# A change to a kernel

A Trainium2 kernel in raw Bass. Each change is traced through the code before it is run; then its result is given, and at the end why.

## The inputs

From the reference program:

~~~python
kernel_name = 'mk_xattn_ffn_d2_seqx_r8_52d185'
~~~

The reference program's inputs, by name, type and shape:

~~~text
x: float32 [4, 256, 256]
ctx_512: float32 [4, 256, 64]
mask_SxS2_bk1: bool [256, 256]
mask_BxS2_bf0: bool [4, 256]
L0_xattn_Wq: float32 [2048, 256]
L0_xattn_w_kc_q: float32 [16, 128, 192]
L0_xattn_w_kc_kv: float32 [16, 128, 64]
L0_xattn_W_qr: float32 [16, 192, 64]
L0_xattn_W_kr: float32 [16, 64, 64]
L0_xattn_Wo: float32 [256, 2048]
L0_ffn_w_fc: float32 [1024, 256]
L0_ffn_w_proj: float32 [256, 1024]
L1_xattn_Wq: float32 [64, 64]
L1_xattn_bq: float32 [64]
L1_xattn_Wk: float32 [64, 64]
L1_xattn_bk: float32 [64]
L1_ffn_w_router: float32 [256]
L1_ffn_b_router: float32 []
L1_ffn_norm1_w: float32 [256]
L1_ffn_wv: float32 [256, 256]
L1_ffn_bv: float32 [256]
L1_ffn_wo: float32 [256, 256]
L1_ffn_norm2_w: float32 [256]
L1_ffn_w_gate: float32 [256, 704]
L1_ffn_w_up: float32 [256, 704]
L1_ffn_w_down: float32 [704, 256]
~~~

## The kernel

This version passes the check below. Parts that the changes do not touch are left out, as marked.

~~~python
from contextlib import ExitStack
import concourse.bass as bass
from concourse import mybir
ALU = mybir.AluOpType
ACT = mybir.ActivationFunctionType
AX = mybir.AxisListType.X
F32 = mybir.dt.float32
F32R = mybir.dt.float32r
BF16 = mybir.dt.bfloat16
U16 = mybir.dt.uint16
U8 = mybir.dt.uint8
FP8 = mybir.dt.float8e4
ABSMAX = bass.bass_isa.ReduceOp.absmax
P = 128
B, S, D = 4, 256, 256
# ... lines 16 to 18 left out
H, K, DC, DCQ, R = 16, 128, 64, 192, 64
PAIRS = H // 2
RT = 2 * DCQ // P
CH = 512
# ... lines 23 to 45 left out
QSTEPS = 2 * RT
ALLQ = PAIRS * QSTEPS
GROUPS = 2 * PAIRS
SCALE_ROUND = GROUPS - 4
QUIET = GROUPS - 2
OWN_FIRST = (1, QUIET - 1, QUIET)
def folds_at(g):
    p = g // 2 + 2
    if p >= PAIRS:
        return (None, None)
    return ((p, 0), None) if g % 2 == 0 else ((p, 1), (p, 2))
def late_fold_at(g):
    p = (g + 1) // 2
    return p if g % 2 and 2 <= p < PAIRS else None
# ... lines 60 to 76 left out
B_SQ = B_CQ + RT * S
CB = B_SQ + RT * S
M_N1, M_N2, M_BV, M_BQ, M_BK, M_BR = 0, 2, 4, 6, 7, 8
CM = 9
def build(nc, x, ctx_t, ctx_n, blob, const_a, const_b, wq1_t, wk1_t, attn_mask, key_mask,
          w_fc_t, w_proj_t, small, w_router, wv_t, wo, w_gate, w_up, w_down, out):
    with ExitStack() as ctx:
        def sb(name, shape, dt=F32):
            return ctx.enter_context(nc.sbuf_tensor(name, shape, dt))
        def sem(name):
            return ctx.enter_context(nc.semaphore(name))
# ... lines 88 to 106 left out
        stats = sb("stats", [P, NT, 6])
        mv = sb("mv", [P, NT, 2])
        c_ve = sb("c_ve", [P, NT])
        c_y = sb("c_y", [P, NT])
        c_t = sb("c_t", [P, NT])
        c_q = sb("c_q", [P, NT])
        c_y1 = sb("c_y1", [P, NT])
        rstd = sb("rstd", [P, NT])
        r1 = sb("r1", [P, NT])
        r2 = sb("r2", [P, NT])
        ssq = sb("ssq", [P, NT])
        score = sb("score", [P, NT])
        c_m = sb("c_m", [P, NT])
        c_r = sb("c_r", [P, NT])
        routed = sb("routed", [P, NT], mybir.dt.uint32)
        minus_half = sb("minus_half", [P, NT])
        pad = sb("pad", [P, P])[:]
        ones = sb("ones", [P, P])[:]
        wcol = sb("wcol", [P, 1])
        wdiag = sb("wdiag", [P, 2])
        ws = sb("ws", [P, 2])
        wsi = sb("wsi", [P, 2])
        wsi20 = sb("wsi20", [P, 2])
        spread = sb("spread", [P, 3, NT])
        negmean = sb("negmean", [P, NT])
        xscale = sb("xscale", [P, NT])
        xshift = sb("xshift", [P, NT])
        cast = sb("cast", [P, 4])
        zmax = sb("zmax", [P, 2 * FT0])
        sc = sb("sc", [P, 16])
        wd = sb("wd", [P, FT1, D])
        wd_high = sb("wd_high", [P, FT1, D], F32R)
        wd_rest = sb("wd_rest", [P, FT1, D], F32R)
        with ExitStack() as loop_only:
            def part(name, shape, dt=F32R):
                return loop_only.enter_context(nc.sbuf_tensor(name, shape, dt))
            cT = part("cT", [P, PAIRS, TOK], F32)
            wkvo = part("wkvo", [P, PAIRS, D], F32)
            prob += [part(f"prob_{i}", [P, 2, S], F32) for i in range(1, PROBS - 1)]
            probT = [part(f"probT_{i}", [P, 2, S], F32) for i in range(2)]
            kva = part("kva", [P, NT, DC], F32)
            xnT = [part(f"xnT{i}", [P, DK, TOK]) for i in range(2)]
            w1 = [[part(f"w1_{j}_{i}", [P, DK, 2 * DCQ]) for i in range(2)] for j in range(2)]
            wqk = [part(f"wqk_{j}", [P, 2 * P], F32) for j in range(2)]
            uT = [part(f"uT_{j}", [P, CH], F32) for j in range(2)]
# ... lines 152 to 157 stand in the diff
        wgu_high = sb("wgu_high", [P, DK, 2 * FF1], F32R)
        wgu_rest = sb("wgu_rest", [P, DK, 2 * FF1], F32R)
        tail_all = sb("tail_all", [P, 2 * 2 * RT * CH])
        qk1 = sb("qk1", [P, NT, S])
        mbias = sb("mbias", [P, NT, S])
        wr = sb("wr", [P, D])
        with ExitStack() as attention_only:
            def early(name, shape, dt=F32):
                return attention_only.enter_context(nc.sbuf_tensor(name, shape, dt))
            relu = early("relu", [P, FT0, TOK])
            wvs = early("wvs", [P, DK, D])
            wos = early("wos", [P, DK, D])
            ctx1 = early("ctx1", [HK1, TOK])
            proj1 = early("proj1", [HK1, 2, TOK])
            mA = early("mA", [P, 2, S], U8)
            mK = early("mK", [P, B, S], U8)
            wqk1 = early("wqk1", [HK1, 2, HK1])
        weights_only.close()
        gated_hi = sb("gated_hi", [P, FT1, CH], F32R)
        gated_lo = sb("gated_lo", [P, FT1, CH], F32R)
        tail_hi = sb("tail_hi", [P, DK, CH], F32R)
        tail_lo = sb("tail_lo", [P, DK, CH], F32R)
        tailT = sb("tailT", [P, DK, TOK])
        h_rows = sb("h_rows", [P, NT, D])
        at_rows = sb("at_rows", [P, NT, D])
        tails = [tail_all[:, i * 2 * RT * CH:(i + 1) * 2 * RT * CH].rearrange("p (a r s) -> p a r s", a=2, r=RT)
                 for i in range(2)]
        wst = xn[:].rearrange("p t d -> p (t d)")
        wst2 = ctxT[:].rearrange("p a t -> p (a t)")
        t16 = tail_all[:].bitcast(BF16)
        h8_top = t16[:, 0:FT0 * TOK].rearrange("p (f t) -> p f t", f=FT0)
        h8_base = tail_all[:].bitcast(FP8)[:, 2 * FT0 * TOK:3 * FT0 * TOK].rearrange("p (f t) -> p f t", f=FT0)
        x8_base, x8_above, x8_below = (w.rearrange("p (t d) -> p t d", t=NT)
                                       for w in (tail_all[:].bitcast(FP8)[:, 2 * FT0 * TOK:2 * FT0 * TOK + NT * D],
                                                 bf_m[:, 0, :].bitcast(FP8), bf_m[:, 1, :].bitcast(FP8)))
        x8T = t16[:, FT0 * TOK + NT * D:FT0 * TOK + NT * D + DK * TOK].rearrange("p (k t) -> p k t", k=DK)
        h8_half = [w[:, 0:TOK].rearrange("p (f s) -> p f s", f=FT0)
                   for w in (bf_m[:, 0, :].bitcast(FP8), bf_m[:, 1, :].bitcast(FP8), prob[0][:, 0, :].bitcast(FP8))]
        wg = blobs[:, 0:DK * FF1].rearrange("p (a b) -> p a b", a=DK)
        wu = blobs[:, DK * FF1:2 * DK * FF1].rearrange("p (a b) -> p a b", a=DK)
        wvo = cb[:, 0:DK * D].rearrange("p (a b) -> p a b", a=DK)
        bvo = cb[:, DK * D:(DK + 1) * D]
        bvb = cb[:, (DK + 1) * D:(DK + 1) * D + DK * P].rearrange("p (a b) -> p a b", a=DK)
        bank = [ctx.enter_context(nc.psum_tensor(f"bank{i}", [P, 512], F32)) for i in range(8)]
        pq, pu = [bank[0], bank[4], bank[7]], bank[2]
        pS, pV, last_pV = [bank[i] for i in SCORE_BANK], bank[4], [bank[1], bank[3]]
        def fold_bank(f, i):
            if f < 2:
                return bank[i] if f == 0 and i < 3 else bank[7]
            return pu if i < 3 else pq[0]
        d_x, d_ca, d_cb, d_ctx, d_small, d_mask = (sem(n) for n in
                                                    ("d_x", "d_ca", "d_cb", "d_ctx", "d_small", "d_mask"))
        d_router, d_x2 = sem("d_router"), sem("d_x2")
        d_id, d_first, shift_ready = sem("d_id"), sem("d_first"), sem("shift_ready")
        ones_ready = sem("ones_ready")
        d_blob = [sem(f"d_blob{i}") for i in range(NBLOB)]
        d_wqk1, d_fc, d_pr, d_ffn1, d_wvo, d_out = (sem(n) for n in
                                                    ("d_wqk1", "d_fc", "d_pr", "d_ffn1", "d_wvo", "d_out"))
        dve_step, pool_step = sem("dve_step"), sem("pool_step")
        variance_ready, power_ready = sem("variance_ready"), sem("power_ready")
        ident16_ready = sem("ident16_ready")
        norm_ready, gate_done = sem("norm_ready"), sem("gate_done")
        turned = sem("turned")
        turned_copied = sem("turned_copied")
        qk_ready, qk_copied = sem("qk_ready"), sem("qk_copied")
        kv_turned, kv_ready, kva_ready = (sem(n) for n in ("kv_turned", "kv_ready", "kva_ready"))
# ... lines 224 to 229 stand in the diff
        ctx1_here, q_ready = sem("ctx1_here"), sem("q_ready")
        u_ready, u_copied = sem("u_ready"), sem("u_copied")
        scores_ready, max_ready, probs_ready = sem("scores_ready"), sem("max_ready"), sem("probs_ready")
        probsT_ready, probsT_copied = sem("probsT_ready"), sem("probsT_copied")
        sum_turned, normed, pv_ready, cT_copied = sem("sum_turned"), sem("normed"), sem("pv_ready"), sem("cT_copied")
        attn_ready, x1_ready = sem("attn_ready"), sem("x1_ready")
        wmax_ready, wmax_turned, wdiag_ready = sem("wmax_ready"), sem("wmax_turned"), sem("wdiag_ready")
        wmax_here, wscale_ready, wcast_ready, w8_ready = (sem(n) for n in
                                                         ("wmax_here", "wscale_ready", "wcast_ready", "w8_ready"))
        pad_ready, turned_max, cast_ready = sem("pad_ready"), sem("turned_max"), sem("cast_ready")
        everywhere = sem("everywhere")
        inv_ready, v_ready, x8_ready = sem("inv_ready"), sem("v_ready"), sem("x8_ready")
        x8T_ready, x8T_copied = sem("x8T_ready"), sem("x8T_copied")
        z_ready, z_copied = sem("z_ready"), sem("z_copied")
        hscale_ready = sem("hscale_ready")
        half_ready, top_ready, h8_ready = sem("half_ready"), sem("top_ready"), sem("h8_ready")
        z2_ready = sem("z2_ready")
        mlp_ready, x2_ready = sem("mlp_ready"), sem("x2_ready")
        mbias_ready = sem("mbias_ready")
        gated_ready, soft_ready, x3_ready = sem("gated_ready"), sem("soft_ready"), sem("x3_ready")
        vo_ready, vo_copied = sem("vo_ready"), sem("vo_copied")
        bvb_ready, d_gate, mask_scaled = sem("bvb_ready"), sem("d_gate"), sem("mask_scaled")
        wgu_rounded, wgu_low = sem("wgu_rounded"), sem("wgu_low")
        tail_high, tail_low = sem("tail_high"), sem("tail_low")
        res_ready, h_ready, ssq_ready = sem("res_ready"), sem("h_ready"), sem("ssq_ready")
        h2_ready = sem("h2_ready")
        gate_ready, silu_ready, act_ready = sem("gate_ready"), sem("silu_ready"), sem("act_ready")
        down_ready, y_ready, base_ready = sem("down_ready"), sem("y_ready"), sem("base_ready")
        base_added, shifted_ready = sem("base_added"), sem("shifted_ready")
        v_first, shift3_ready = sem("v_first"), sem("shift3_ready")
        gated_high, gated_low = sem("gated_high"), sem("gated_low")
        wd_rounded, wd_low, down_taken = sem("wd_rounded"), sem("wd_low"), sem("down_taken")
        ident = ca[:, A_ID:A_ID + P]
        cosq = cb[:, B_CQ:B_CQ + RT * S].rearrange("p (r s) -> p r s", r=RT)
        sinq = cb[:, B_SQ:B_SQ + RT * S].rearrange("p (r s) -> p r s", r=RT)
        def w_view(f, start, n, parts=2):
            return wb[f % NBLOB][:, start:start + parts * n].rearrange("p (h n) -> p h n", h=parts)
        def w1_parts_of(w, i, folded):
            heads = folded[:, 0:2 * DCQ].rearrange("p (h u n) -> p h u n", h=2, u=2)
            shared = w[:, i, 2 * P:3 * P].rearrange("p (u h n) -> p h u n", u=2, h=2)
            return ((w[:, i, 0:2 * P].rearrange("p (h u n) -> p h u n", h=2, u=2), heads[:, :, :, 0:DC]),
                    (shared, heads[:, :, :, DC:HALF]))
        def w8_piece(j):
            half, lo = j // (W8_PIECES // 2), j % (W8_PIECES // 2) * PIECE
            dst = (wfc8, wpr8)[half][:].rearrange("p a b -> p (a b)")
            return half, (wst, wst2)[half][:, lo:lo + PIECE], dst[:, lo:lo + PIECE], \
                bf_m[:].rearrange("p a t -> p (a t)")[:, j % 4 * PIECE:(j % 4 + 1) * PIECE]
        def q_bank(m):
            return bank[Q_BANK[m]] if m < QSTEPS else pq[m % RT]
        def rots(n):
            return rot_low[n % 2][:], rot_up[:], rot_z[n % 2][:]
# ... lines 281 to 308 left out
        def _(sp):
# ... lines 310 to 326 left out
            for f in range(NBLOB, PAIRS):
# ... lines 328 to 334 left out
            sp.wait_ge(outer_ready, PAIRS)
# ... lines 336 to 353 left out
        def _(pool):
# ... lines 355 to 367 left out
            def join(n, r):
                pool.wait_ge(rot_ready, RT * n + r + 1)
                low, up, rz = rots(n)
                if r == 2:
                    pool.tensor_tensor(rz[:, 0, :], rz[:, 0, :], rz[:, 1, :], ALU.add).then_inc(joined, 1)
                else:
                    pool.tensor_tensor(low[:, r, :], low[:, r, :], up[:, r, :], ALU.add).then_inc(joined, 1)
# ... lines 375 to 403 left out
            for g in range(GROUPS):
# ... lines 405 to 409 left out
                if n < GROUPS:
                    for r in range(RT):
# ... lines 412 to 433 left out
            for b in range(2, B):
                ins = mask_rows(b)
            ins.then_inc(mbias_ready, 1)
            for n, i in enumerate(GATE_ROUNDS):
                w, cols = wgu_parts[i]
                pool.wait_ge(wgu_rounded, n + 1)
                pool.tensor_tensor(wgu_rest[:, :, cols], w, wgu_high[:, :, cols].bitcast(F32), ALU.subtract)\
                    .then_inc(wgu_low, 1)
            def powers(n, gr, a, o):
                lo, hi = gr * NT // 2, (gr + 1) * NT // 2
                power(n, a[:, lo:hi], minus_half[:, lo:hi], o[:, lo:hi])
            def shifted_tiles(gr):
                pool.wait_ge(vo_copied, 3)
                for t in range(gr * NT // 2, (gr + 1) * NT // 2):
                    pool.wait_ge(norm_ready, NT + t + 1)
                    pool.tensor_tensor(atbuf(t), xn[:, t, :], bvo, ALU.add).then_inc(shifted_ready, 1)
            powers(4, 0, c_ve, c_y)
            powers(5, 0, c_ve, c_y)
            powers(6, 0, c_q, c_y1)
            shifted_tiles(0)
            powers(7, 0, c_ve, c_y)
            powers(8, 1, c_ve, c_y)
            powers(9, 1, c_ve, c_y)
            powers(10, 1, c_q, c_y1)
            shifted_tiles(1)
            powers(11, 1, c_ve, c_y)
            pool.wait_ge(norm_ready, 2 * NT)
            pool.wait_ge(h2_ready, NT)
            for gr in range(2):
                lo, hi = gr * NT // 2, (gr + 1) * NT // 2
                pool.tensor_tensor(qk1[:, lo:hi, :], xs[:, lo:hi, :], xn[:, lo:hi, :], ALU.add).then_inc(base_ready, 1)
        @block.scalar
        def _(act):
            def turned_copy(first, dst, done, parts):
                for n, i in enumerate(parts):
                    act.wait_ge(turned, first + n + 1)
                    act.copy(dst[:, i % 2, (i // 2) * CH:(i // 2 + 1) * CH], bank[4 + i][:]).then_inc(done, 1)
            def fold_copy(f, i):
                pW = fold_bank(f, i)
                if i < PREPS:
                    act.wait_ge(prep_ready, PREPS * f + i + 1)
                else:
                    act.wait_ge(outer_ready, f + 1)
                if i < 2:
                    for to, src in w1_parts_of(w1[f % 2][0], i, pW):
                        ins = act.copy(to, src)
# ... lines 480 to 485 stand in the diff
            fold_copy(0, 1)
            turned_copy(0, xnT[0], turned_high, (0, 1))
            act.wait_ge(shift_ready, 1)
            for t in range(4, NT):
                act.activation(xn[:, t, :], xs[:, t, :], ACT.Identity, bias=negmean[:, t:t + 1],
                               scale=rstd[:, t:t + 1]).then_inc(norm_ready, 1)
            fold_copy(0, 2)
            turned_copy(2, xnT[0], turned_high, (2, 3))
            def u_copy(n):
                act.wait_ge(u_ready, 2 * (n + 1))
                if n >= 2:
                    act.wait_ge(scores_ready, UNITS * (n - 1))
                act.copy(uT[n % 2][:], pu[:]).then_inc(u_copied, 1)
            fold_copy(0, 3)
            fold_copy(1, 0)
            for i in range(2):
                act.wait_ge(kv_turned, i + 1)
                act.copy(ktmp[:, i * CH:(i + 1) * CH], bank[i][:]).then_inc(kv_ready, 1)
            fold_copy(1, 1)
            u_copy(0)
            fold_copy(1, 2)
            fold_copy(1, 3)
            def exponentials(n):
                act.wait_ge(max_ready, n + 1)
                if n >= PROBS:
                    act.wait_ge(probsT_ready, n - PROBS + 1)
                elif n == PROBS - 1:
                    act.wait_ge(kva_ready, 1)
                for st in range(2):
                    ins = act.activation(prob[n % PROBS][:, st, :], pS[n % UNITS][:, st * S:(st + 1) * S], ACT.Exp,
                                         bias=negmax[:, n % UNITS, st:st + 1],
                                         accum_out=rsum[:, n % PROBS, st:st + 1])
                ins.then_inc(probs_ready, 1)
            def turned_probs(n):
                act.wait_ge(probsT_ready, n + 1)
                if n >= UNITS:
                    act.wait_ge(pv_ready, n // UNITS)
                act.copy(probT[n % UNITS][:].rearrange("p a s -> p (a s)"), pS[n % UNITS][:]).then_inc(probsT_copied, 1)
            def context_copy(g):
                act.wait_ge(pv_ready, g + 1)
                act.copy(cT[:, g // 2, g % 2 * CH:(g % 2 + 1) * CH], pV[:]).then_inc(cT_copied, 1)
            def last_context_copy(a):
                act.wait_ge(pv_ready, GROUPS + a)
                at = CH + a * S
                act.copy(cT[:, PAIRS - 1, at:at + S], last_pV[a][:, 0:S]).then_inc(cT_copied, 1)
            def wd_round(i):
                act.wait_ge(d_ffn1, 32)
                p, k = wd_parts[i]
                act.copy(wd_high[p, k, :], wd[p, k, :]).then_inc(wd_rounded, 1)
            def w8_cast(j):
                half, src, _, step = w8_piece(j)
                act.wait_ge(wscale_ready, 1)
                if j >= 4:
# ... lines 539 to 550 stand in the diff
                exponentials(n + 3)
                u_copy(g + 1)
                turned_probs(n)
                turned_probs(n + 1)
                first, second = folds_at(g)
                if first is not None:
                    fold_copy(*first)
                turned_probs(n + 2)
                turned_probs(n + 3)
                if second is not None:
                    fold_copy(*second)
                if g in WD_ROUNDS:
# ... lines 563 to 568 stand in the diff
            exponentials(n + 2)
            u_copy(QUIET + 1)
            turned_probs(n)
            exponentials(n + 3)
            w8_cast(1)
            turned_probs(n + 1)
            w8_cast(2)
            turned_probs(n + 2)
            w8_cast(3)
            turned_probs(n + 3)
            for j in range(4, W8_PIECES):
                w8_cast(j)
            n = UNITS * (QUIET + 1)
            context_copy(QUIET)
            exponentials(n)
            exponentials(n + 1)
            exponentials(n + 2)
            turned_probs(n)
            exponentials(n + 3)
            turned_probs(n + 1)
            turned_probs(n + 2)
            turned_probs(n + 3)
            last_context_copy(0)
            last_context_copy(1)
            def round_gate(i):
                act.wait_ge(d_gate, 32)
                w, cols = wgu_parts[i]
                act.copy(wgu_high[:, :, cols], w).then_inc(wgu_rounded, 1)
            def qk_copy(b):
                act.wait_ge(qk_ready, 4 + b + 1)
                act.activation(qk1[:, 2 * b:2 * b + 2, :].rearrange("p a s -> p (a s)"), bank[QK_BANK[b]][:], ACT.Copy,
                               scale=float(HK1) ** -0.5).then_inc(qk_copied, 1)
            def x8T_copies(c):
                act.wait_ge(x8T_ready, c + 1)
                for k in range(DK):
                    act.copy(x8T[:, k, c * CH:(c + 1) * CH],
                             bank[4 + 2 * c + k][:]).then_inc(x8T_copied, 1)
            def z_square(n):
                c, ft = n // FT0, n % FT0
                act.wait_ge(z_copied, n + 1)
                r = relu[:, ft, c * CH:(c + 1) * CH]
                act.activation(r, r, ACT.Square).then_inc(z2_ready, 1)
            act.wait_ge(d_mask, 32)
            for b in range(2, B):
                act.activation(mbias[:, 2 * b:2 * b + 2, :], mA[:], ACT.Copy, scale=MASKED).then_inc(mask_scaled, 1)
            act.wait_ge(d_small, 16)
            for i in range(2):
                for c in range(2):
                    n = 2 * i + c
                    act.wait_ge(qk_ready, n + 1)
                    act.activation(proj1[:, i, c * CH:(c + 1) * CH], bank[4 + n][0:HK1, :], ACT.Identity,
# ... lines 620 to 635 left out
            act.copy(bvo, vo_bank(2)).then_inc(vo_copied, 1)
# ... lines 637 to 692 left out
            def high_part(n):
# ... lines 694 to 697 left out
                act.copy(gated_hi[0:rows_of(ft), ft, :], gatedT(ft)).then_inc(gated_high, 1)
# ... lines 699 to 730 left out
        def _(dve):
# ... lines 732 to 749 left out
            def normalise(t):
                return dve.tensor_scalar(xn[:, t, :], xs[:, t, :], mv[:, t, 0:1], rstd[:, t:t + 1],
                                         ALU.subtract, ALU.mult)
            def w1_low(f, i):
                dve.wait_ge(w1_high, 2 * f + i + 1)
                for (to, src), (high, _) in zip(w1_parts_of(w1[f % 2][1], i, fold_bank(f, i)),
                                                w1_parts_of(w1[f % 2][0], i, fold_bank(f, i))):
                    ins = dve.tensor_tensor(to, src, high.bitcast(F32), ALU.subtract)
                ins.then_inc(w1_parts, 1)
            def turned_low(i):
                dst = (i % 2, slice((i // 2) * CH, (i // 2 + 1) * CH))
                dve.wait_ge(turned_high, i + 1)
                dve.tensor_tensor(xnT[1][:, dst[0], dst[1]], bank[4 + i][:], xnT[0][:, dst[0], dst[1]].bitcast(F32),
                                  ALU.subtract).then_inc(turned_copied, 1)
# ... lines 764 to 767 left out
            def rope_parts(m):
                n, r = m // RT, m % RT
                low, up, rz = rots(n)
                return (low[:, r, :], up[:, r, :]) if r < 2 else (rz[:, 0, :], rz[:, 1, :])
            def rope_straight(m):
                n, r = m // RT, m % RT
                dve.wait_ge(q_ready, m + 1)
                src = q_bank(m)
                if r == 0 and n >= 2:
                    dve.wait_ge(u_ready, 2 * (n - 2) + 1)
                if r < 2 and n:
                    dve.wait_ge(joined, RT * (n - 1) + r + 1)
                if r == 2 and n >= 2:
                    dve.wait_ge(u_ready, 2 * (n - 1))
                dve.tensor_tensor(tokens(rope_parts(m)[0]), tokens(src[:]), angles(cosq, r), ALU.mult)
            def rope_crossed(m, lo):
                r, src, crossed, to = m % RT, q_bank(m), rope_parts(m)[1], DC - lo
# ... lines 785 to 810 left out
            for i in range(2, 4):
                turned_low(i)
            rope(1)
            rope(2)
            w1_low(1, 0)
            rope(3)
            rope(4)
            w1_low(1, 1)
            rope(5)
            dve.wait_ge(d_id, 16)
            dve.tensor_copy(ident16[:], ident)
            dve.tensor_scalar(twice16[:], ident, 2.0, None, ALU.mult).then_inc(ident16_ready, 1)
            def x1_tiles(i):
                t = 2 * i
                dve.wait_ge(attn_ready, i + 1)
                dve.tensor_tensor(xs[:, t:t + 2, :].rearrange("p t d -> p (t d)"), bank[OUT_BANK[i]][:],
                                  xs[:, t:t + 2, :].rearrange("p t d -> p (t d)"), ALU.add).then_inc(x1_ready, 1)
                dve.wait_ge(x1_ready, i + 1)
                for a in range(2):
                    dve.bn_stats(stats[:, t + a, :], xs[:, t + a, :])
                dve.tensor_reduce(spread[:, 0, t:t + 2], xs[:, t:t + 2, :], AX, ALU.max)
                return dve.tensor_reduce(spread[:, 1, t:t + 2], xs[:, t:t + 2, :], AX, ALU.min)
            def wd_part(i):
                p, k = wd_parts[i]
                dve.wait_ge(wd_rounded, i + 1)
                dve.tensor_tensor(wd_rest[p, k, :], wd[p, k, :], wd_high[p, k, :].bitcast(F32),
                                  ALU.subtract).then_inc(wd_low, 1)
            def largest_score(n):
                dve.wait_ge(scores_ready, n + 1)
                if n >= UNITS:
                    dve.wait_ge(probs_ready, n - UNITS + 1)
                dve.tensor_reduce(negmax[:, n % UNITS, :], pS[n % UNITS][:].rearrange("p (a s) -> p a s", a=2), AX,
                                  ALU.max, negate=True).then_inc(max_ready, 1)
            def inverse_sum(n):
                dve.wait_ge(probs_ready, n + 1)
                dve.reciprocal(rinv[:, n % PROBS, :], rsum[:, n % PROBS, :]).then_inc(sum_turned, 1)
            def weight_largest(i):
                dve.wait_ge((d_fc, d_pr)[i], 16)
                if i == 0:
                    dve.wait_ge(kva_ready, 1)
                dve.tensor_reduce(pad[:, i:i + 1], (wst, wst2)[i], AX, ALU.max, apply_absolute_value=True)\
                    .then_inc(wmax_ready, 1)
            def w8_round(j):
                _, src, dst, step = w8_piece(j)
                dve.wait_ge(wcast_ready, j + 1)
                in_order(dve.scalar_tensor_tensor(out=src, in0=step, scalar=1.5 * 2.0 ** 14, in1=src,
# ... lines 857 to 870 stand in the diff
                inverse_sum(n + 2)
                rope_crossed(m, DC)
                rope_straight(m + 1)
                inverse_sum(n + 3)
                rope_crossed(m + 1, 0)
                rope_crossed(m + 1, DC)
                if first is not None:
                    w1_low(*first)
                if g == SCALE_ROUND:
                    dve.wait_ge(wmax_turned, 1)
                    in_order(dve.tensor_reduce(wcol[:], pu[:, 0:P], AX, ALU.max))
                    dve.tensor_scalar(wdiag[:], ident[:, 0:2], wcol[:], None, ALU.mult).then_inc(wdiag_ready, 1)
                if g == SCALE_ROUND + 1:
                    dve.wait_ge(wmax_here, 1)
                    in_order(dve.tensor_scalar(ws[:], pu[:, P:P + 2], 1.0 / FP8_MAX, 1e-6, ALU.mult, ALU.max))
                    in_order(dve.reciprocal(wsi[:], ws[:]))
                    dve.tensor_scalar(wsi20[:], wsi[:], 2.0 ** 20, None, ALU.mult).then_inc(wscale_ready, 1)
                rope(m + 2)
                if g in LARGEST_ROUNDS:
                    weight_largest(LARGEST_ROUNDS.index(g))
                if g in WD_ROUNDS:
                    wd_part(WD_ROUNDS.index(g))
            n = UNITS * QUIET
            largest_score(n)
            largest_score(n + 1)
# ... lines 896 to 901 stand in the diff
            inverse_sum(n + 3)
            for j in range(1, W8_PIECES):
                w8_round(j)
            n = UNITS * (QUIET + 1)
            largest_score(n)
            largest_score(n + 1)
            largest_score(n + 2)
            inverse_sum(n)
            largest_score(n + 3)
            inverse_sum(n + 1)
            inverse_sum(n + 2)
            inverse_sum(n + 3)
            x1_tiles(0)
            x1_tiles(1)
            in_order(x1_tiles(B - 2))
            for t in range(NT - 2):
                dve.bn_aggr(mv[:, t, :], stats[:, t, :])
            dve.wait_ge(attn_ready, B)
            dve.tensor_tensor(xs[:, NT - 2:NT, :].rearrange("p t d -> p (t d)"), bank[OUT_BANK[B - 1]][:],
                              xs[:, NT - 2:NT, :].rearrange("p t d -> p (t d)"), ALU.add).then_inc(x1_ready, 1)
            dve.wait_ge(x1_ready, B)
            for t in range(NT - 2, NT):
                ins = dve.bn_stats(stats[:, t, :], xs[:, t, :])
            in_order(ins)
            for t in range(NT - 2, NT):
                ins = dve.bn_aggr(mv[:, t, :], stats[:, t, :])
            in_order(ins)
            dve.tensor_scalar(c_ve[:], mv[:, :, 1], 1e-5, None, ALU.add).then_inc(variance_ready, 1)
            dve.tensor_reduce(spread[:, 0, NT - 2:NT], xs[:, NT - 2:NT, :], AX, ALU.max)
            in_order(dve.tensor_reduce(spread[:, 1, NT - 2:NT], xs[:, NT - 2:NT, :], AX, ALU.min))
            dve.wait_ge(variance_ready, 3)
            mean = mv[:, :, 0]
            dve.tensor_scalar(negmean[:], mean, -1.0, None, ALU.mult)
            dve.tensor_tensor(spread[:, 0, :], spread[:, 0, :], mean, ALU.subtract)
            in_order(dve.tensor_tensor(spread[:, 1, :], mean, spread[:, 1, :], ALU.subtract))
            in_order(dve.tensor_tensor(spread[:, 2, :], spread[:, 0, :], spread[:, 1, :], ALU.max))
            newton(3, rstd)
            in_order(dve.tensor_tensor(spread[:, 0, :], spread[:, 2, :], rstd[:], ALU.mult))
            dve.tensor_reduce(pad[:, 0:1], spread[:, 0, :], AX, ALU.max).then_inc(pad_ready, 1)
            row0 = ident[:, 0:1]
            dve.wait_ge(turned_max, 1)
            in_order(dve.tensor_reduce(sc[:, 4:5], bank[0][:, 0:P], AX, ALU.max))
            dve.tensor_scalar(cast[:, 0:1], sc[:, 4:5], FP8_MAX * 1e-6, row0, ALU.max, ALU.mult).then_inc(cast_ready, 1)
            dve.wait_ge(everywhere, 1)
            in_order(dve.tensor_scalar(sc[:, 2:3], bank[2][:, 0:1], 1.0 / FP8_MAX, None, ALU.mult))
            in_order(dve.reciprocal(sc[:, 3:4], sc[:, 2:3]))
# ... lines 948 to 965 left out
            for n in range(2 * FT0):
                c, ft = n // FT0, n % FT0
                dve.wait_ge(z_ready, n + 1)
                dve.tensor_scalar(relu[:, ft, c * CH:(c + 1) * CH], bank[n % 4][:], 0.0, 0.0, ALU.max, ALU.max,
# ... lines 970 to 998 left out
            def gate_scores(gr):
                for t in range(*groups[gr]):
                    dve.scalar_tensor_tensor(out=xn[:, t, :], in0=xs[:, t, :], scalar=mv[:, t, 0:1], in1=qk1[:, t, :],
                                             op0=ALU.subtract, op1=ALU.mult).then_inc(gate_done, 1)
# ... lines 1003 to 1098 left out
            def tail_lows(c):
                for k in range(DK):
                    dve.wait_ge(tail_high, 2 * c + k + 1)
                    dve.scalar_tensor_tensor(out=tail_lo[:, k, :], in0=bank[4 + 2 * c + k][:],
                                             scalar=sm[:, M_N2 + k:M_N2 + k + 1], in1=tail_hi[:, k, :].bitcast(F32),
                                             op0=ALU.mult, op1=ALU.subtract).then_inc(tail_low, 1)
# ... lines 1105 to 1118 left out
            def low_part(n):
# ... lines 1120 to 1122 left out
                dve.tensor_tensor(gated_lo[0:m, ft, :], gatedT(ft), gated_hi[0:m, ft, :].bitcast(F32),
                                  ALU.subtract).then_inc(gated_low, 1)
# ... lines 1125 to 1197 left out
        def _(pe):
# ... lines 1199 to 1210 left out
            def prep(f, i):
# ... lines 1212 to 1215 left out
                pW = fold_bank(f, i)
# ... lines 1217 to 1230 left out
                elif f == 1:
                    pe.wait_ge(wqk_ready, f + 1)
                else:
                    pe.wait_ge(rot_ready, RT * (2 * f - 1) + 4)
                if i < 2:
                    o = pW[:, 0:2 * DCQ].rearrange("p (h u n) -> p h u n", h=2, u=2)
# ... lines 1237 to 1240 left out
                elif i == 2:
                    blob_f = wb[f % NBLOB]
                    for r, (lo, hi) in enumerate(((0, DC), (DC, P), (0, P))):
                        at = 0 if r < 2 else P
                        ins = pe.matmul(pW[:, at + lo:at + hi], blob_f[:, C_QR + r * P:C_QR + (r + 1) * P],
                                        blob_f[:, C_KR + lo:C_KR + hi], start=True, stop=True)
                else:
                    for h in range(2):
                        ins = pe.matmul(pW[h * DC:(h + 1) * DC, 0:D], w_view(f, C_KCKV, DC)[:, h, :],
                                        w_view(f, C_WO, D)[:, h, :], start=True, stop=True)
                    ins.then_inc(outer_ready, 1)
                    return
                ins.then_inc(prep_ready, 1)
            def turn_keys():
                pe.wait_ge(kva_ready, 1)
                pe.wait_ge(rot_ready, 2)
                for t in range(NT):
                    for h in range(2):
                        ins = pe.matmul(bank[t // 4][h * DC:(h + 1) * DC, t % 4 * P:(t % 4 + 1) * P], kva[:, t, :], ident,
                                        start=True, stop=True)
                    if t % 4 == 3:
                        ins.then_inc(kv_turned, 1)
            def latent_q(m):
                f, c, r = m // QSTEPS, m % QSTEPS // RT, m % RT
                if m % QSTEPS == 0:
                    pe.wait_ge(w1_parts, 2 * f + 2)
                if m in (0, RT):
                    pe.wait_ge(turned_copied, 2 * c + 2)
                if m > QSTEPS + 2:
                    pe.wait_ge(rot_ready, m - 2)
                    if m % RT == 0 and late_fold_at(m // RT - 2) is not None:
                        pe.wait_ge(wkvo_ready, late_fold_at(m // RT - 2) + 1)
                    if m % RT == 1:
                        pe.wait_ge(cT_copied, m // RT - 2)
                elif m == QSTEPS + 2:
                    pe.wait_ge(wkvo_ready, 2)
                elif m == QSTEPS + 1:
                    pe.wait_ge(rot_ready, 4)
                elif m == QSTEPS:
                    pe.wait_ge(kv_ready, 1)
                w, x = w1[f % 2], xnT
                for i in range(6):
                    k, (a, b) = i // 3, ((0, 0), (0, 1), (1, 0))[i % 3]
                    ins = pe.matmul(q_bank(m)[:], w[a][:, k, r * P:(r + 1) * P], x[b][:, k, c * CH:(c + 1) * CH],
                                    start=(i == 0), stop=(i == 5))
                ins.then_inc(q_ready, 1)
            def latent_u(n, shared):
# ... lines 1288 to 1293 stand in the diff
                pe.wait_ge(wqk_ready, f + 1)
                if n:
                    pe.wait_ge(u_copied, n)
                if 2 <= n < GROUPS - 2:
                    if n % 2:
                        pe.wait_ge(wqk_ready, n // 2 + 2)
                    else:
                        pe.wait_ge(w1_parts, n + 3)
                elif n == GROUPS - 2:
                    pe.wait_ge(wdiag_ready, 1)
                elif n == GROUPS - 1:
                    pe.wait_ge(wscale_ready, 1)
                for h in range(2):
                    ins = pe.matmul(pu[h * DC:(h + 1) * DC, :], wqk[f % 2][:, h * DC:(h + 1) * DC], low[:, h, :],
                                    start=True, stop=False)
                ins.then_inc(u_ready, 1)
            def scores(g, a):
                b = (2 * g + a) % B
                pe.wait_ge(u_copied, g + 1)
                if g:
                    pe.wait_ge(probsT_copied, UNITS * (g - 1) + 2 * a + 2)
                else:
                    pe.wait_ge(rot_ready, QSTEPS)
                for st in range(2):
                    at = a * S + st * P
                    for h in range(2):
                        lo, hi = h * DC, (h + 1) * DC
                        ins = pe.matmul(pS[2 * a + h][:, st * S:(st + 1) * S], uT[g % 2][lo:hi, at:at + P],
                                        ktmp[lo:hi, b * S:(b + 1) * S], start=True, stop=True)
                        if st == 1:
                            ins.then_inc(scores_ready, 1)
            def turn_probs(n):
                pe.wait_ge(normed, n + 1)
                for lt in range(2):
                    for st in range(2):
                        ins = pe.transpose(pS[n % UNITS][:, lt * S + st * P:lt * S + (st + 1) * P],
                                           prob[n % PROBS][:, st, lt * P:(lt + 1) * P], ident)
                ins.then_inc(probsT_ready, 1)
            def context_of(g, a, o):
                b = (2 * g + a) % B
                for lt in range(2):
                    for h in range(2):
                        ins = pe.matmul(o[h * DC:(h + 1) * DC, :], kva[:, 2 * b + lt, :], probT[2 * a + h][:, lt, :],
                                        start=(lt == 0), stop=(lt == 1))
                return ins
            def contexts(g):
# ... lines 1340 to 1342 left out
                else:
                    pe.wait_ge(cT_copied, g)
                    pe.wait_ge(rot_ready, min(RT * (g + 2) + 2, ALLQ))
# ... lines 1346 to 1354 left out
            def project(t, f):
                return pe.matmul(bank[OUT_BANK[t // 2]][:, t % 2 * D:(t % 2 + 1) * D], cT[:, f, t * P:(t + 1) * P],
                                 wkvo[:, f, :], start=(f == 0 and t % 2 == 0), stop=(f == PAIRS - 1 and t % 2 == 1))
            def project_ahead(n):
                t, f = n // (PAIRS - 1), n % (PAIRS - 1)
                if f == 0:
                    pe.wait_ge(cT_copied, 2 * (PAIRS - 1) - 1 + t // B)
                if n == 0:
                    pe.wait_ge(rot_ready, ALLQ)
                    pe.wait_ge(wkvo_ready, PAIRS)
                if f == 0 and t == 4:
                    pe.wait_ge(u_copied, GROUPS)
                if f == 0 and t == 6:
                    pe.wait_ge(cT_copied, 2 * PAIRS - 1)
                project(t, f)
            def project_last(i):
                pe.wait_ge(cT_copied, 2 * PAIRS - 1 + max(i - 1, 0))
                for t in (2 * i, 2 * i + 1):
                    ins = project(t, PAIRS - 1)
                ins.then_inc(attn_ready, 1)
            pe.wait_ge(ones_ready, 1)
            for _ in range(WARM):
# ... lines 1377 to 1388 left out
            for m in range(RT, QSTEPS):
# ... lines 1390 to 1412 left out
            for g in range(QUIET):
                n, m = UNITS * g, RT * (g + 2)
                first, second = folds_at(g)
                small_tiles(g)
                for r in range(RT):
# ... lines 1418 to 1423 left out
                if g == SCALE_ROUND:
                    pe.wait_ge(wmax_ready, 2)
                    pe.wait_ge(u_copied, g + 2)
                    pe.transpose(pu[:, 0:P], pad, ident).then_inc(wmax_turned, 1)
                if g == SCALE_ROUND + 1:
                    pe.wait_ge(wdiag_ready, 1)
                    pe.wait_ge(u_copied, g + 2)
                    pe.matmul(pu[:, P:P + 2], ones, wdiag[:], start=True, stop=True).then_inc(wmax_here, 1)
# ... lines 1432 to 1435 left out
            n = UNITS * QUIET
            small_tiles(QUIET)
            latent_u(QUIET + 1, 1)
# ... lines 1439 to 1447 left out
            n = UNITS * (QUIET + 1)
            small_tiles(QUIET + 1)
# ... lines 1450 to 1461 left out
            ahead(50, NT * (PAIRS - 1))
            project_last(B - 1)
            pe.wait_ge(x1_ready, B)
            def keep_busy(n, spare, w=CH):
                for _ in range(n):
# ... lines 1467 to 1490 left out
            def expand(n):
# ... lines 1492 to 1496 left out
                for k in range(DK):
                    ins = pe.matmul(bank[n % 4][:], wfc8[:, k, ft * P:(ft + 1) * P],
                                    x8T[:, k, c * CH:(c + 1) * CH], start=(k == 0), stop=(k == DK - 1))
# ... lines 1500 to 1502 left out
            for i in range(2):
                for c in range(2):
                    pe.matmul(bank[4 + 2 * i + c][0:HK1, :], wqk1[:, i, :], ctx1[:, c * CH:(c + 1) * CH],
# ... lines 1506 to 1546 left out
            def contract(t):
# ... lines 1548 to 1550 left out
                for part, ready in ((h8_base, h8_ready), (h8_top, top_ready)):
                    pe.wait_ge(ready, t + 1)
                    for ft in range(FT0):
                        ins = pe.matmul(o, part[:, ft, t * P:(t + 1) * P], wpr8[:, ft, :],
                                        start=(part is h8_base and ft == 0), stop=(part is h8_top and ft == FT0 - 1))
# ... lines 1556 to 1663 left out
def kernel(x, ctx_512, mask_SxS2_bk1, mask_BxS2_bf0, L0_xattn_Wq, L0_xattn_w_kc_q, L0_xattn_w_kc_kv,
# ... lines 1665 to 1672 left out
    def paired(w):
        return w.reshape(PAIRS, 2, w.shape[1], w.shape[2]).transpose(0, 2, 1, 3).reshape(PAIRS, w.shape[1], -1)
    wq = paired(a(L0_xattn_Wq).reshape(H, K, D))
    wo_t = paired(a(L0_xattn_Wo).T.reshape(H, K, D))
    def diagonal(w):
        heads = w.reshape(PAIRS, 2, w.shape[1], w.shape[2])
        o = np.zeros((PAIRS, 2, w.shape[1], 2, w.shape[2]), np.float32)
        for h in range(2):
            o[:, h, :, h, :] = heads[:, h]
        return o.reshape(PAIRS, 2 * w.shape[1], 2 * w.shape[2])
# ... lines 1683 to 1710 left out
~~~

## The check

Each version is built for the chip and then run in the instruction-level simulator with its race detector on. The run must end, and the outputs must be finite and agree with the reference within bounds. A version can fail by a data race, a semaphore race, a deadlock, NaN or inf, wrong values, a read of memory that it has not written, or a refusal by the build. The simulator fills memory that was never written with NaN and refuses most reads of bytes that still belong to an earlier tile. The race detector takes semaphore waits and drains, with what follows from them, as order. Queue order serves between TensorE's matmuls and transposes, except in the row-tile case below; on another engine it does not order a compute instruction's write after an earlier compute instruction's read, whatever the distance. It also counts as data races, when nothing orders them, two engines on one PSUM bank and 32-partition quadrant, reads included; two matmuls from different row tiles of one tiling mode into one bank and quadrant; and two Pool instructions in which different Q7 cores both read or both write the same 16 partitions, the cores being counted from each operand's start partition. A wait on an engine's compute instruction covers its earlier compute instructions. Most reads of SBUF or PSUM bytes last written under another tensor's name are refused, padding included.

## Change 1, to the kernel above

~~~diff
--- before.py
+++ after.py
@@ -152,6 +152,8 @@
             rot_low = [part(f"rot_low{j}", [P, 2, CH], F32) for j in range(2)]
             rot_up = part("rot_up", [P, 2, CH], F32)
             rot_z = [part(f"rot_z{j}", [P, 2, CH], F32) for j in range(2)]
+            rz_high, rz_low = part("rz_high", [P, CH]), part("rz_low", [P, CH])
+            wqs = [[part(f"wqs_{j}_{i}", [P, P]) for i in range(2)] for j in range(2)]
             prob += [part(f"prob_{PROBS - 1}", [P, 2, S], F32)]
             probT += [part(f"probT_{i}", [P, 2, S], F32) for i in range(2, UNITS)]
         ctxn = prob[PROBS - 1][:].rearrange("p a s -> p (a s)").rearrange("p (t d) -> p t d", t=NT)
@@ -224,6 +226,8 @@
         prep_ready, w1_high, w1_parts = sem("prep_ready"), sem("w1_high"), sem("w1_parts")
         outer_ready = sem("outer_ready")
         wqk_ready = sem("wqk_ready")
+        wqs_rounded, wqs_parts, rz_rounded, rz_parts = (sem(n) for n in
+                                                        ("wqs_rounded", "wqs_parts", "rz_rounded", "rz_parts"))
         wkvo_ready = sem("wkvo_ready")
         turned_high = sem("turned_high")
         rot_ready, joined = sem("rot_ready"), sem("joined")
@@ -480,6 +484,7 @@
                     ins.then_inc(w1_high, 1)
                 elif i == 2:
                     act.copy(wqk[f % 2][:], pW[:, 0:2 * P]).then_inc(wqk_ready, 1)
+                    act.copy(wqs[f % 2][0][:], pW[:, P:2 * P]).then_inc(wqs_rounded, 1)
                 else:
                     act.copy(wkvo[:, f, :], pW[:, 0:D]).then_inc(wkvo_ready, 1)
             fold_copy(0, 0)
@@ -539,12 +544,16 @@
                     act.wait_ge(w8_ready, j - 3)
                 act.activation(step, src, ACT.Abs, scale=wsi20[:, half:half + 1])
                 act.activation(src, src, ACT.Copy, scale=wsi[:, half:half + 1]).then_inc(wcast_ready, 1)
+            def rz_round(n):
+                act.wait_ge(joined, RT * n + 3)
+                act.copy(rz_high[:], rot_z[n % 2][:, 0, :]).then_inc(rz_rounded, 1)
             for g in range(QUIET):
                 n = UNITS * g
                 if late_fold_at(g) is not None:
                     fold_copy(late_fold_at(g), 3)
                 if g:
                     context_copy(g - 1)
+                rz_round(g + 1)
                 exponentials(n)
                 exponentials(n + 1)
                 exponentials(n + 2)
@@ -563,6 +572,7 @@
                     wd_round(WD_ROUNDS.index(g))
             n = UNITS * QUIET
             context_copy(QUIET - 1)
+            rz_round(QUIET + 1)
             exponentials(n)
             exponentials(n + 1)
             w8_cast(0)
@@ -857,14 +867,29 @@
                                                   op0=ALU.max, op1=ALU.subtract))
                 dve.scalar_tensor_tensor(out=dst, in0=step, scalar=1.5 * 2.0 ** 14, in1=src,
                                          op0=ALU.max, op1=ALU.subtract).then_inc(w8_ready, 1)
+            def wqs_low(f):
+                dve.wait_ge(wqs_rounded, f + 1)
+                dve.tensor_tensor(wqs[f % 2][1][:], wqk[f % 2][:, P:2 * P], wqs[f % 2][0][:].bitcast(F32),
+                                  ALU.subtract).then_inc(wqs_parts, 1)
+            def rz_rest(n):
+                dve.wait_ge(rz_rounded, n)
+                if n > 1:
+                    dve.wait_ge(u_ready, 2 * n)
+                dve.tensor_tensor(rz_low[:], rot_z[n % 2][:, 0, :], rz_high[:].bitcast(F32),
+                                  ALU.subtract).then_inc(rz_parts, 1)
+            wqs_low(0)
+            wqs_low(1)
             for g in range(QUIET):
                 n, m = UNITS * g, RT * (g + 2)
                 first, second = folds_at(g)
+                if g % 2 == 0 and 2 <= g // 2 + 1 < PAIRS:
+                    wqs_low(g // 2 + 1)
                 largest_score(n)
                 largest_score(n + 1)
                 largest_score(n + 2)
                 inverse_sum(n)
                 largest_score(n + 3)
+                rz_rest(g + 1)
                 rope_straight(m)
                 inverse_sum(n + 1)
                 rope_crossed(m, 0)
@@ -896,6 +921,7 @@
             largest_score(n + 2)
             inverse_sum(n)
             largest_score(n + 3)
+            rz_rest(QUIET + 1)
             inverse_sum(n + 1)
             w8_round(0)
             inverse_sum(n + 2)
@@ -1288,6 +1314,14 @@
                 f = n // 2
                 low, _, rz = rots(n)
                 pe.wait_ge(joined, RT * n + 2 + shared)
+                if shared and n:
+                    pe.wait_ge(wqs_parts, f + 1)
+                    pe.wait_ge(rz_parts, n)
+                    wh, wl = wqs[f % 2]
+                    pe.matmul(pu[:], wh[:], rz_high[:], start=False, stop=False)
+                    pe.matmul(pu[:], wh[:], rz_low[:], start=False, stop=False)
+                    pe.matmul(pu[:], wl[:], rz_high[:], start=False, stop=True).then_inc(u_ready, 1)
+                    return
                 if shared:
                     pe.matmul(pu[:], wqk[f % 2][:, P:2 * P], rz[:, 0, :], start=False, stop=True).then_inc(u_ready, 1)
                     return
~~~

### Trace

1. Hunks in order.
- Allocation: adds `rz_high`, `rz_low` ([P, CH], F32R, one buffer each) and four `wqs` tiles ([P, P], F32R) among the loop-only tensors.
- Semaphores: `wqs_rounded`, `wqs_parts`, `rz_rounded`, `rz_parts`.
- `fold_copy`, i == 2: a second ScalarE copy, out of `pW[:, P:2 * P]` into `wqs[f % 2][0]`, after the copy that raises `wqk_ready`.
- ScalarE: `rz_round(g + 1)` at the start of each round, and `rz_round(QUIET + 1)`.
- VectorE: `wqs_low(0)`, `wqs_low(1)`, then `wqs_low(g // 2 + 1)` on even rounds; `rz_rest(g + 1)` and `rz_rest(QUIET + 1)` after `largest_score(n + 3)`.
- PE: `latent_u(n, 1)` for n > 0 becomes three F32R matmuls into `pu`, with waits on `wqs_parts` and `rz_parts`.

2. Space and operands. The growth is 2 x 2048 + 4 x 512 = 6144 bytes per partition. The total cannot be formed from the printed lines. ScalarE reads PSUM in `fold_copy` and SBUF in `rz_round`, and writes SBUF; VectorE's `wqs_low` and `rz_rest` have SBUF inputs only, all starting at partition 0. PE reads F32R tiles written as F32R. All are legal.

3. `rz_high` has one buffer; does the next `rz_round` overwrite it under a reader? `rz_round(g + 1)` stands in ScalarE round g. The preceding `u_copy(g)` waits `u_ready >= 2 * (g + 1)`, which includes all of `latent_u(g, 1)`. For g = 2 that is 6, past u(2). That matmul waited `rz_parts >= 2`, so VectorE's read of the old `rz_high` is also behind it. For `rz_round(1)` there is no earlier use, and for `rz_round(QUIET + 1)`, `u_copy(QUIET)` in the last loop round does the same work. Ordered.

4. `rz_low`: `rz_rest(n)` waits `u_ready >= 2 * n` for n > 1, so u(n - 1) has read it. At n = 1 nothing has read it. The source `rot_z[n % 2][:, 0, :]` is final at `joined >= RT * n + 3` (RT = 3; 6 for n = 1), which ScalarE waited before raising `rz_rounded`. VectorE inherits that. Its rewrite in `rope_straight` with r == 2 waits `u_ready >= 2 * (n - 1)`, i.e. u(n - 2), which is behind both new readers through `rz_parts`.

5. Can the new waits form a cycle? ScalarE's round g needs `joined` 3(g + 1) + 3. The rotations for n = g + 1 come from `rope(m + 2)` in VectorE round g - 1, whose needs on ScalarE (among them `w1_high`, `wkvo_ready`, `cT_copied`, `probs_ready` and the new `rz_rounded`) lie in ScalarE round g - 1. For g = 0 it is `rope(5)` before the loop. `rz_rest(g + 1)` follows scores that depend on `u_copied` g + 1 and earlier `probsT_copied`. Pool's joins and `small_tiles` are partly left out; the printed lines show no cycle.

6. `wqs` and `wqk` reuse: `fold_copy(f + 2, 2)` runs in round 2f + 1, after `u_copy(2f + 2)`. By then u(2f + 1) has waited `wqs_parts >= f + 1`. VectorE's reads of `wqk` and `wqs[f % 2][0]`, and PE's reads of both parts, are behind it. `wqs_low` indexing: g = 0 gives 1, refused by 2 <=; g = 2 gives 2. Each f is done once. Its wait covers ScalarE's earlier `wqk` copy too.

7. Now the PSUM side of the added copy. The lines are `act.copy(wqk[f % 2][:], pW[:, 0:2 * P]).then_inc(wqk_ready, 1)` and then `act.copy(wqs[f % 2][0][:], pW[:, P:2 * P]).then_inc(wqs_rounded, 1)`. `wqk_ready` used to signal the last ScalarE read of that fold. Now one read follows it. Who overwrites `pW` on the strength of `wqk_ready`?

8. f = 0: `fold_bank(0, 2)` is bank[2] = `pu`. `latent_u(0, 0)` waits `wqk_ready >= 1` and `joined >= 2`. The second join needs `rope(1)`, which stands after `turned_low(2)` and `turned_low(3)`. Those wait for `turned_high` 3 and 4, raised by `turned_copy(2, ...)` after `fold_copy(0, 2)` on ScalarE. That happens to cover the added copy.

9. f = 1: `fold_bank(1, 2)` and `fold_bank(1, 3)` are both bank[7]. `prep(1, 3)` writes `pW[h * DC:(h + 1) * DC, 0:D]`, columns 0 to 255, over all four quadrants. The printed guard for f == 1 is `pe.wait_ge(wqk_ready, f + 1)`, value 2, met by the first copy of `fold_copy(1, 2)`. The added copy reads bank[7] columns 128 to 255 after that increment. A wait covers an engine's earlier instructions, not its later ones, so this guard does not hold PE back from that read. The condition heading the branch is in left-out lines, but the wait fits exactly this reuse.

10. f >= 2 in the loop: `folds_at(1)` gives (2, 2), in `pu`. ScalarE round 1 issues `u_copy(2)`, `turned_probs(4..7)`, then `fold_copy(2, 2)`. In PE's following round `latent_u(3, 0)` writes all of `pu` with start=True. Its waits are `joined >= 11`, `wqk_ready >= 2` and `>= 3` (n odd: 3 // 2 + 2), and `u_copied >= 3`. `u_copy(2)` precedes the fold copies. `joined` 11 rests on VectorE's rope for m = 10 in round 1, which waits for nothing of `fold_copy(2, 2)`. Scores of group 2 need `probsT_copied` at most 8, also earlier on ScalarE. The PE wait on `wqs_parts` is only in the shared part, after `latent_u(n, 0)` has written. So `wqk_ready` 3 is the only link, and it stops one copy short.

11. Could a `cT_copied` wait in between help? `latent_q(13)` waits `cT_copied >= 2`, raised by `context_copy(1)` after the fold copies, but m = 13 belongs to the r loop of round 2, which follows `small_tiles(2)`. The body of `small_tiles` is left out; the call `latent_u(QUIET + 1, 1)` right after `small_tiles(QUIET)` points to the unshared part lying inside it. The same pattern recurs for each later pair.

12. Consequence: a PE write and a ScalarE read meet on the same PSUM bank and quadrants, without order. The Trainium skill's PSUM page says hardware does not arbitrate such a pair and asks for a semaphore guard by bank and quadrant. The data could also be wrong, but the detector meets the unordered pair first, at bank[7] for fold 1 and then at `pu` for fold 2. The remaining new buffers are ordered and no build rule is visibly broken, so a data race is the forecast.

Verdict before the run: it fails with a data race (chance of passing: 7 in 100).

### Result

The version failed with a data race.

~~~text
PsumBankConflict: PSUM bank conflict (core 0): PE WRITE(bank7) and the earlier Activation READ(bank7) both use PSUM bank 7, partitions 0-31, and nothing orders them: the earlier instruction is Activation instruction #24 and engine PE is only synchronized with Activation instructions through #23.
Prior Instruction I-464 : ACT TensorCopy out=[dt.float32r@wqs_1_0_set:[[128, 128], [1, 128]]] in=[dt.float32@bank7_set+128:[[512, 128], [1, 128]]]  update:S[wqs_rounded]++1
Current Instruction I-2779 :  PE Matmult wait:S[wqk_ready]>=2 out=[dt.float32@bank7_set:[[512, 64], [1, 256]]] in=[dt.float32@blobs_set+3072:[[4096, 128], [1, 256]], dt.float32@blobs_set+2944:[[4096, 128], [1, 64]]] start_tensor_calc=True stop_tensor_calc=True tile_size=(128, 64) tile_position=(0, 0) 
~~~

## Trying a fix

Steps 7 and 9 already found this fault. ACT #24 is the added copy into `wqs_1_0`, reading bank7 from column 128. The PE matmul of `prep(1, 3)` waits `wqk_ready` >= 2, which covers ScalarE only through #23. Step 10's `pu` case is the same slip. The increment must follow both reads.

~~~diff
--- before.py
+++ after.py
@@ -484,6 +484,6 @@
                     ins.then_inc(w1_high, 1)
                 elif i == 2:
+                    act.copy(wqs[f % 2][0][:], pW[:, P:2 * P]).then_inc(wqs_rounded, 1)
                     act.copy(wqk[f % 2][:], pW[:, 0:2 * P]).then_inc(wqk_ready, 1)
-                    act.copy(wqs[f % 2][0][:], pW[:, P:2 * P]).then_inc(wqs_rounded, 1)
                 else:
                     act.copy(wkvo[:, f, :], pW[:, 0:D]).then_inc(wkvo_ready, 1)
@@ -869,5 +869,5 @@
                                          op0=ALU.max, op1=ALU.subtract).then_inc(w8_ready, 1)
             def wqs_low(f):
-                dve.wait_ge(wqs_rounded, f + 1)
+                dve.wait_ge(wqk_ready, f + 1)
                 dve.tensor_tensor(wqs[f % 2][1][:], wqk[f % 2][:, P:2 * P], wqs[f % 2][0][:].bitcast(F32),
                                   ALU.subtract).then_inc(wqs_parts, 1)
~~~

With the copies swapped, every wait on `wqk_ready` covers both PSUM reads of the fold, at bank7 and at `pu`. `wqs_low` reads `wqk` as well, so its wait moves to `wqk_ready`, which also covers the earlier `wqs` copy. The counts stay one per fold. What remains is a fault hidden so far: 6144 more loop-only bytes shift later tensors whose guards are partly left out, and the order inside `small_tiles` is likely but not seen. Chance of passing: 77 in 100.

The patched version failed with a data race.

~~~text
RaceCondition: Single-core race (core 0)
WRITE(prob_3) without proper synchronization with prior op WRITE(mA) that updates d_mask to 16, but this WRITE only waited on d_mask >= 0. The prior op is SDMA packets on HWDGE queue of SP (qSPDynamicHW) engines 0,1,2,3,4,5,6,7,8,9,10,11,12,13,14,15 (#25 on engine 0).
Prior Instruction I-87 :  SP DMACopy out=[dt.uint8@mA_set:[[512, 128], [256, 2], [1, 256]]] in=[dt.uint8@in_attn_mask_set:[[256, 128], [32768, 2], [1, 256]]] queue=qSPDynamicHW mode=Copy oob_is_err=True cce_op=AluOpType.bypass single_packet=False ant_dge_precooked=True  update:S[d_mask]+=16
Current Instruction I-1102 : ACT Activation out=[dt.float32@prob_3_set+256:[[512, 128], [1, 256]], dt.float32@rsum_set+7:[[8, 128], [1, 1]]] in=[dt.float32@bank6_set+256:[[512, 128], [1, 256]], dt.float32@negmax_set+7:[[8, 128], [1, 1]], 1, 0] func=ActivationFunctionType.Exp  update:S[probs_ready]++1
~~~

### A second try, on top of the first

The PSUM fault of the first try is gone; a placement fault that it hid now shows. The SP DMA into `mA` (I-87) and ScalarE's `Exp` into `prob_3` (I-1102) share bytes, and ScalarE waited on `d_mask` for 0 only. The change allocates 2 x 2048 + 4 x 512 = 6144 bytes before `prob_3`. Counted from `cT`, `prob_3` moves from 106496 to 112640, and the parts end at 118784 instead of 112640. `mA` keeps its place, which likely was just past the old end. `mK` and `wqk1` follow it and are likely loaded early too. A wait of ScalarE on `d_mask` would only order a mask that the loop then overwrites. The three can be given their 6144 bytes of distance back; a spacer before `mA` gives it and leaves the other tensors in place.

~~~diff
--- before.py
+++ after.py
@@ -172,4 +172,5 @@
             ctx1 = early("ctx1", [HK1, TOK])
             proj1 = early("proj1", [HK1, 2, TOK])
+            early("loop_gap", [P, 2 * CH + 4 * P])
             mA = early("mA", [P, 2, S], U8)
             mK = early("mK", [P, B, S], U8)
~~~

The spacer holds 1536 words, 6144 bytes, so `mA`, `mK` and `wqk1` stand to the end of the loop-only parts as they did in the passing kernel. Nothing below them moves. The risks are the peak of SBUF, which cannot be totalled from the printed lines, and later tensors such as `at_rows` that overlay the three at other offsets than before, with guards that are partly left out. Chance of passing: 77 in 100.

The patched version passed the check.

The run confirms the two fixes together, though not on a chip: the copy order for `bank[7]`, and the distance for `mA`. The spacer was not run alone, and no run named `pu`. That cures both faults. The offsets and the place of `mA` rest on left-out lines; `mK` and `wqk1` were never named by a run. The cost is an unused 6144-byte spacer; `wqs_rounded` is now raised for no printed wait.

## Why change 1 failed

Two rules decide the case. First, by the check, a wait covers an engine's earlier instructions only, and two engines on one PSUM bank and quadrant need order. Before the change the `wqk` copy was ScalarE's only read of that fold, so its increment closed the reuse by PE.

Second, tensors of closed scopes share SBUF with later ones, and a name gives no order. `loop_only` is closed before the tensors of `attention_only` are allocated, so a mask loaded while the loop runs is safe only where it lies clear of live loop tensors. The new parts stand before the last `prob` and `probT` parts and push these up, `prob_3` into `mA` by the message; before the change the placement kept them apart. Restoring the distance removes the shared bytes, where a wait of ScalarE on `d_mask` would leave the loop writing over the mask.

A chip is exposed to both. The Trainium skill's PSUM page says that hardware does not arbitrate a TensorE write against a ScalarE access in one bank and quadrant, raises `PSUM_COLLISION`, and that colliding reads mostly return wrong data. Overlaid SBUF bytes would lose mask or probabilities.

The trace in hindsight. Step 9 decided the first run and holds: the condition that it took from left-out lines is settled by the message. Steps 10 and 11, the second race at `pu`, rest on the unseen body of `small_tiles`. No run settled them, and the patched version lacks that hazard, since the increment follows both reads there too. Step 2 counted the 6144 bytes rightly, but the trace did not ask which later tensors overlay the moved parts, and step 12 took the buffers as done. That question would have raised the second fault. Step 5's absence of a cycle was partly unseen; the patched version, with the same loops, completes in the simulator.

To carry over. When a second read of a PSUM bank is added behind a copy that already raises a semaphore, find every writer that reuses the bank on that semaphore and check that the increment comes after the last read, or that the writer also waits for something that follows that read. If the copies are then swapped, recheck readers that relied on the other semaphore. When tensors are added inside a scope whose space is reused, check which later tensors, above all those loaded early, the moved ones now overlap.
